# A change to a kernel

A Trainium2 kernel in raw Bass. Each change is traced through the code before it is run; then its result is given, and at the end why.

## The inputs

The reference program's inputs, by name, type and shape:

~~~text
x: float32 [6250, 128]
src: int32 [200000]
dst: int32 [200000]
edge_attr_16: float32 [200000, 16]
edge_weight: float32 [200000]
L0_gnn_w_q: float32 [128, 128]
L0_gnn_w_k: float32 [128, 128]
L0_gnn_w_v: float32 [128, 128]
L0_gnn_w_o: float32 [128, 128]
L0_gnn_b_o: float32 [128]
L1_gnn_W_rel: float32 [128, 128]
L1_gnn_b_rel: float32 [128]
L1_gnn_W_root: float32 [128, 128]
L2_gnn_W_self: float32 [2, 128, 128]
L2_gnn_b_self: float32 [2, 128]
L2_gnn_W_neigh: float32 [2, 128, 128]
L2_gnn_b_neigh: float32 [2, 128]
L2_gnn_layer_bias: float32 [2, 128]
L2_gnn_W_agg: float32 [128, 128]
L2_gnn_b_agg: float32 [128]
L3_gnn_W: float32 [4, 128, 32]
L3_gnn_a_l: float32 [4, 32, 1]
L3_gnn_a_r: float32 [4, 32, 1]
L3_gnn_bias: float32 [128]
~~~

## The kernel

This version passes the check below. Parts that the changes do not touch are left out, as marked.

~~~python
from contextlib import ExitStack
import concourse.bass as bass
from concourse import mybir
P = 128
N = 6250
E = 200000
D = 128
EDGE_ATTRS = 16
TILES = -(-E // P)
BLOCKS = -(-N // P)
GROUP = 7
GROUPS = BLOCKS // GROUP
# ... lines 13 to 15 left out
HEADS3, DH3 = 4, 32
SCALE0 = DH0 ** -0.5
EPS = 1e-5
SLOPE = 0.2
ROW3 = HEADS3 * (DH3 + 2)
BIG = 1e38
PAIRS = BLOCKS * P // 2
BPAIRS = P // 2
# ... lines 24 to 26 left out
HALVES2 = 2
HALF = SEG // HALVES2
# ... lines 29 to 31 left out
BATCH = 8
# ... lines 33 to 41 left out
BANK = 512
# ... lines 43 to 62 left out
WEIGHTED, SIGMOID, COUNTED = range(NSEG)
# ... lines 64 to 68 left out
WIN = 64
# ... lines 70 to 77 left out
HALVES = P // WIN
# ... lines 79 to 84 left out
TAB_KINDS = 3
T_SRC, T_CARRY, T_PLACE = range(TAB_KINDS)
SUB = 8
CLAIM = 32
HOTS = 2
assert ROUNDS3 * DEPTH == WINDOWS - 1 and HALVES * WIN == P and TCOLS3 * P >= WINDOWS * WIN
# ... lines 91 to 101 stand in the diff
ACT = mybir.ActivationFunctionType
AX = mybir.AxisListType.X
# ... lines 104 to 110 left out
def build(nc, x, src, dst, edge_attr, edge_weight, w, out):
    ctx = ExitStack()
    with ctx:
        def sb(name, shape, dt=F32):
            return ctx.enter_context(nc.sbuf_tensor(name, shape, dt))
        def sem(name):
            return ctx.enter_context(nc.semaphore(name))
        def dram(name, shape, dt=F32):
# ... lines 119 to 124 left out
        head_table = dram("head_table", [BLOCKS * P, ROW3])
        right_table = dram("right_table", [BLOCKS * P, HEADS3])
# ... lines 127 to 131 left out
        tab_d = dram("tab_d", [TCOLS3 * HALVES, P, TAB_KINDS, WIN])
        step_d = dram("step_d", [STEP_KINDS, TCOLS3 * P], I32)
        X = sb("X", [P, BLOCKS, D])
        ARENA = 20608
        field = sb("field", [P, ARENA + 2 * BLOCKS * D])
        arena = field[:, 0:ARENA]
        H2flat = field[:, ARENA:ARENA + BLOCKS * D]
        H = field[:, ARENA + BLOCKS * D:].rearrange("p (b f) -> p b f", f=D)
# ... lines 140 to 146 stand in the diff
        iota = sb("iota", [P, P])
        pidx = sb("pidx", [P, 1])
        ident = sb("ident", [P, P])
        ones = sb("ones", [P, P])
        epst = sb("epst", [P, 1])
        cnt = sb("cnt", [P, BLOCKS])
        inv_mean2 = sb("inv_mean2", [P, BLOCKS])
        W_NAMES = ("q", "k", "v", "o", "rel", "root", "self0", "self1", "neigh0", "neigh1", "agg", "heads", "left", "right")
        B_NAMES = ("o", "rel", "self0", "neigh0", "layer0", "self1", "neigh1", "layer1", "agg", "out")
        params = sb("params", [P, len(W_NAMES) + len(B_NAMES), D])
        w_all = params[:, 0:len(W_NAMES), :]
        W = {k: w_all[:, i, :] for i, k in enumerate(W_NAMES)}
        bias = {k: params[:, len(W_NAMES) + i, :] for i, k in enumerate(B_NAMES)}
# ... lines 160 to 180 left out
        before = sb("before", [P, 3, BLOCKS])
        first_edge = sb("first_edge", [P, BLOCKS], I32)
        w_lr = sb("w_lr", [P, 2 * HEADS3])
        right = sb("right", [P, BLOCKS, HEADS3])
# ... lines 185 to 204 left out
            def piece(n):
                at[0] += n
                assert at[0] <= base.shape[-1], (at[0], base.shape)
                return base[:, at[0] - n:at[0]]
            return piece
        piece = carve(arena)
        attr_stage = piece(6 * P * EDGE_ATTRS)
        TR = piece(TCOLS * FIELDS * P).rearrange("p (c k e) -> p c k e", k=FIELDS, e=P)
        piece = carve(H2flat)
# ... lines 214 to 218 left out
        piece = carve(arena)
# ... lines 220 to 228 left out
        HALF_COLS = BPAIRS * HALF
# ... lines 230 to 234 left out
        piece = carve(arena)
        piece((CRING - 1) * HALVES2 * HALF_COLS)
        src_t, dst_t, turned_t, dst_f = (piece(TCOLS3 * P) for _ in range(4))
        fin_vsT = piece(GROUP * D)
        piece(2 * BLOCKS)
        place_t = turned_t
# ... lines 241 to 251 stand in the diff
        rows3 = piece(ROWS3 * ROW3)
        rows = rows3.rearrange("p (t h f) -> p t h f", h=HEADS3, f=DH3 + 2)
        same_b = piece(P + 1)[0:WIN, :]
        flag_b = piece(4)[0:WIN, :]
        piece = carve(work[:, :, :].rearrange("p i f -> p (i f)"))
# ... lines 257 to 269 left out
        psum = ctx.enter_context(nc.psum_tensor("psum", [P, 8 * BANK], F32))
        ps = [psum[:, i * 2 * BANK:(i + 1) * 2 * BANK] for i in range(4)]
        banks = psum[:, 0:BANKS * BANK]
        build_banks = psum[:, 0:BUILD_BANKS * BANK]
        ps_tab = psum[:, TAB_BANK * BANK:TAB_BANK * BANK + FIELDS * CHUNK].rearrange("p (k s) -> p k s", k=FIELDS)
        ps_y0 = psum[:, TAB_BANK * BANK + FIELDS * CHUNK:TAB_BANK * BANK + FIELDS * CHUNK + D + 2]
        ps_y = [psum[:, i * BANK:i * BANK + D] for i in range(CRING)]
# ... lines 277 to 282 stand in the diff
        loaded_w = sem("loaded_w")
        consts = sem("consts")
# ... lines 285 to 291 left out
        norm_stats = sem("norm_stats")
        sqrt_loaded = sem("sqrt_loaded")
        norm_sum = sem("norm_sum")
        norm_root = sem("norm_root")
        norm_scaled = sem("norm_scaled")
        normed = sem("normed")
# ... lines 298 to 325 left out
        y_copied = sem("y_copied")
# ... lines 327 to 338 left out
        adj_loaded = [sem(f"adj_loaded{i}") for i in range(CRING)]
        h_staged = sem("h_staged")
        h_turned = sem("h_turned")
        hT_copied = sem("hT_copied")
# ... lines 343 to 346 left out
        block_sum = sem("block_sum")
        block_root = sem("block_root")
# ... lines 349 to 359 stand in the diff
        right_cleared = sem("right_cleared")
# ... lines 361 to 367 stand in the diff
        dst_filled = sem("dst_filled")
        pads_filled = sem("pads_filled")
# ... lines 370 to 390 left out
        tab_place_ready = sem("tab_place_ready")
        tab_stored = sem("tab_stored")
# ... lines 393 to 411 left out
        hot_ready = sem("hot_ready")
        seam_summed = sem("seam_summed")
# ... lines 414 to 419 stand in the diff
        rest = full_tiles - fullc * P
        tail = E - full_tiles * P
# ... lines 422 to 434 left out
        def one(t, b):
            return t[:, b, :] if isinstance(b, int) else t[:, bass.ds(b, 1), :].rearrange("p a f -> p (a f)")
# ... lines 437 to 443 left out
        LAYER_H = ((H2, H), (H, H2), (H2, H))
        NB = BLOCKS
# ... lines 446 to 454 left out
        def ring(layer, j, back=0):
            return (layer * NB + j - back) % CRING
# ... lines 457 to 468 left out
        def _(sp):
# ... lines 470 to 565 left out
            def load_blocks(layer):
                halves_d = adj[LAYER_SEG[layer] * HALVES2:(LAYER_SEG[layer] + 1) * HALVES2]
                def body(b, j, u):
# ... lines 569 to 571 left out
                    slot = ring(layer, j)
# ... lines 573 to 578 left out
                    for h, rows_d in enumerate(halves_d):
                        sp.dma_start(adj_in[slot][h],
                                     rows_d[:, at:at + HALF_COLS] if isinstance(b, int) else rows_d[:, bass.ds(at, HALF_COLS)])\
                            .then_inc(adj_loaded[slot], 16)
# ... lines 583 to 590 left out
            def load_tab(w, i):
                sp.dma_start(win_tab[:, i, :, :].rearrange("p k t -> p (k t)"),
                             tab_d[bass.ds(w, 1), :, :, :].rearrange("a p k t -> (a p) (k t)")).then_inc(tab_loaded[i], 16)
                sp.dma_start(win_step[0:1, i, :, :],
                             step_d.rearrange("(a k) s -> a k s", a=1)[:, :, bass.ds(w * WIN, WIN)]).then_inc(step_loaded[i], 16)
            def load_edges(w, i):
                sp.dma_start(win_dst[:, i, :], span_of(dst_pad, w, P + 2)).then_inc(edges_loaded[i], 16)
                sp.dma_start(win_logw[:, i, :], span_of(logw_pad, w, P)).then_inc(edges_loaded[i], 16)
# ... lines 599 to 618 stand in the diff
            def reload(k, i, ahead, inputs):
# ... lines 620 to 633 left out
            with sp.Fori(0, GROUPS - 1) as g:
                sp.wait_ge(out_ready, g + 1)
                sp.dma_start(out[0:(BLOCKS - GROUP) * P, :].rearrange("(g j p) f -> g p j f", p=P, j=GROUP)[bass.ds(g, 1), :, :, :]
                             .rearrange("a p j f -> (a p) j f"), grp_of(X, g)).then_inc(out_stored, 16)
# ... lines 638 to 643 left out
        def _(pool):
# ... lines 645 to 711 left out
            for half in range(HALVES):
                pp = slice(half * WIN, (half + 1) * WIN)
                for a_, t_, o_ in ((src_pad, src_t, 0), (dst_pad, dst_t, 1)):
                    pool.dma_start(t_[pp, :].bitcast(I32).rearrange("p (c e) -> p c e", e=P),
                                   strided(a_, half * WEDGES + o_, [P, WIN], [HALVES * WEDGES, TCOLS3], [1, P])).then_inc(tabs_loaded, 16)
            tab_w = tab_d.rearrange("(c h) e k t -> e c h k t", h=HALVES)
            def store_tab(kind, t):
                pool.dma_start(tab_w[:, :, :, kind, :].rearrange("e c h t -> e (c h) t"), t.rearrange("e (w t) -> e w t", t=WIN))\
                    .then_inc(tab_stored, 16)
# ... lines 721 to 730 left out
            pool.wait_ge(logw_stored, 16)
# ... lines 732 to 744 stand in the diff
            pool.wait_ge(dst0_loaded, 16)
            pool.wait_ge(right0_ready, 1)
            pool.wait_ge(right_stored, 16)
            for w_ in range(WINDOWS):
# ... lines 749 to 755 stand in the diff
                    if t % CLAIM == 0:
                        pool.wait_ge(row_added, k * ROWS3 + (i * WIN + min(t + CLAIM, n)))
                        pool.sem_inc(window_open, 1)
                    pool.indirect_dma_start(out=rows3[:, (i * WIN + t) * ROW3:(i * WIN + t + 1) * ROW3], out_offset=None, in_=head_table,
                                            in_offset=bass.IndirectOffsetOnAxis(ap=win_tab[:, i, T_SRC, t:t + 1].bitcast(I32), axis=0))\
                        .then_inc(rows_landed[i], 16)
            with pool.Fori(0, ROUNDS3) as k:
                for i in range(DEPTH):
                    gather_rows(k, i, WIN)
# ... lines 765 to 810 stand in the diff
            with act.Fori(0, GROUPS) as g:
                for j in range(GROUP):
                    b = bass.ds(g * GROUP + j, 1)
                    ins = act.activation(one(H, g * GROUP + j), one(X, g * GROUP + j),
                                         ACT.Relu, bias=shift0[:, b], scale=scale0[:, b])
                ins.then_inc(normed, 1)
            act.wait_ge(logits_ready, 5)
            act.activation(TR[:, :, F_SIG, :], LOGITS, ACT.Sigmoid).then_inc(sigmoid_ready, 1)
            act.activation(small[:, 3, 0:1], epst[:, 0:1], ACT.Sqrt).then_inc(sqrt_loaded, 1)
# ... lines 820 to 822 left out
            def take_tab(c):
# ... lines 824 to 828 left out
                act.copy(tab[:, VALUES - 2:, :], ps_tab).then_inc(step_tab_ready, 1)
# ... lines 830 to 832 left out
            def copy_pairs(c, n, summing):
# ... lines 834 to 837 left out
                for j in range(n):
                    half = j // ROUND % 2
                    if j % ROUND == 0:
                        _, word = nc.values_load_multi_w_load_instructions(
# ... lines 842 to 872 left out
            def finish():
                def turned(g):
# ... lines 875 to 879 left out
                for g in range(GROUPS):
                    act.wait_ge(fin_turned, 2 * g + 2)
                    act.copy(fin_vsT, ps[0][:, 0:GROUP * D]).then_inc(fin_turn_copied, 1)
# ... lines 883 to 885 left out
                    act.activation(small[:, 3, 0:GROUP], moments[:, :, 1], ACT.Sqrt, bias=epst[:, 0:1]).then_inc(block_root, GROUP)
                    act.wait_ge(block_scaled, (g + 1) * GROUP)
                    if g == 0:
                        act.wait_ge(y_copied, BLOCKS + DONE0)
                    for j in range(GROUP):
                        b = g * GROUP + j
                        ins = act.activation(H2[:, b, :], X[:, b, :], ACT.Relu, bias=small[:, 5, j:j + 1], scale=small[:, 4, j:j + 1])
                    ins.then_inc(block_normed, GROUP)
            def blocks_of(layer):
                source, target = LAYER_H[layer]
                lag = LAGS[layer]
                def stage_block(b, j):
                    if layer == L2B:
                        act.wait_ge(block_written, b + 1)
# ... lines 900 to 912 stand in the diff
                        act.activation(at[:, 8:9], at[:, 7:8], ACT.Sqrt, bias=epst[:, 0:1]).then_inc(block_root, 1)
                        act.wait_ge(block_scaled, m + (NB + 1))
                        act.activation(one(target, b - lag), one(X, b - lag), ACT.Relu, bias=at[:, 10:11], scale=at[:, 9:10])\
# ... lines 916 to 929 stand in the diff
                act.activation(score[0:n, :, :], score[0:n, :, :], ACT.Exp).then_inc(alphas_ready, 1)
            def copy_blocks(k, i, first, n):
# ... lines 932 to 934 left out
                for j in range(n):
                    if j % 4 == 0:
                        m = min(4, n - j)
                        _, bank = nc.values_load_multi_w_load_instructions(
                            win_step[0:1, i, S_PREV, j:j + m], engines=ACT_ONLY, min_val=0, max_val=(BANKS - 1) * BANK,
                            skip_runtime_bounds_check_because="a bank is one of BANKS by construction")
                        _, at = nc.values_load_multi_w_load_instructions(
                            win_step[0:1, i, S_BLOCK, j:j + m], engines=ACT_ONLY, min_val=0, max_val=(BLOCKS - 1) * AGG_W,
                            skip_runtime_bounds_check_because="a step's block is below BLOCKS by construction")
                    act.wait_ge(row_added, w * WIN + (j + ADDED3))
# ... lines 945 to 951 stand in the diff
                    copy_blocks(k, i, 0, WIN)
            weights(ROUNDS3, 0, LAST_TILES)
# ... lines 954 to 956 left out
            last_bank = (BLOCKS - 1) % BANKS * BANK
# ... lines 958 to 965 stand in the diff
                pe.sem_inc(half_summed[h], HALF0)
            pe.wait_ge(consts, CONSTS)
            pe.wait_ge(tiles_counted, 1)
            pe.matmul(ps[3][0:BCHUNKS, 0:1], tri[0:BCHUNKS, 0:BCHUNKS], tile_row[:, 0, CHUNK - 1:CHUNK], start=True, stop=True)\
                .then_inc(tiles_summed, 1)
            pe.wait_ge(tile_row_ready, 1)
            pe.transpose(ps[3][0:CHUNK, BANK:BANK + BCHUNKS], tile_row[:, 1, :], ident[0:BCHUNKS, 0:BCHUNKS]).then_inc(tile_row_turned, 1)
# ... lines 973 to 981 left out
            def sum_part(b, hi):
                h, at = half_of(hi)
                if hi == 0:
                    pe.wait_ge(y_copied, b + DONE0)
# ... lines 986 to 996 left out
            def add_steps(c, n, summing):
                slot = c % 2
# ... lines 999 to 1045 left out
            def blocks_of(layer):
                source = LAYER_H[layer][0]
                lag = LAGS[layer]
                def wait_source(hi):
                    if layer == L2B:
                        pe.wait_ge(block_written, hi + 1)
                    else:
                        pe.wait_ge(block_normed, layer * NB + hi + 1 + CRING)
                def sums(j, first, end):
                    slot = ring(layer, j)
                    for hi in range(first, end):
                        if j == 0:
                            wait_source(hi)
                        h, at = half_of(hi)
                        mm = pe.matmul(ps_y[slot], source[:, hi, :],
                                       adj_in[slot][h].rearrange("p (g c) -> p g c", c=HALF)[:, :, at:at + 2],
                                       start=(hi == 0), stop=(hi == NB - 1))
                    return mm
                def products_of(n, j):
                    back = ring(layer, j, 1)
                    pe.wait_ge(hT_copied, n + DONE0)
                    pe.wait_ge(yT_copied, n + YT0)
                    pe.wait_ge(o_taken, n)
                    if layer == L1:
                        pe.matmul(ps_o, yT[back], W["rel"], start=True, stop=False)
                        pe.matmul(ps_o, hT[back], W["root"], start=False, stop=True).then_inc(o_ready, 1)
                    else:
# ... lines 1073 to 1114 stand in the diff
                pe.matmul(ps[2][:, BANK:BANK + BLOCKS], ones[:, :], cnt[:, :], start=True, stop=True).then_inc(starts_summed, 1)
            def tables():
                flat = psum[:, :]
# ... lines 1118 to 1187 left out
            pe.wait_ge(y_copied, BLOCKS - 1 + DONE0)
            tables()
            for hi in range(NB):
                sum_part(BLOCKS - 1, hi)
# ... lines 1192 to 1203 stand in the diff
                w = k * DEPTH + i
                tiles = rows[:, i * WIN:i * WIN + n, :, DH3 + 1]
# ... lines 1206 to 1272 left out
        def _(dve):
            done = [0]
            class Chain:
                def __init__(self, per=0, g=None, first=0):
                    self.base, self.n, self.per, self.g = done[0] - per * first, 0, per, g
                def then(self, ins):
                    ins.then_inc(ve, 1)
                    self.n += 1
                    if self.g is None:
                        done[0] += 1
                        dve.wait_ge(ve, self.base + self.n)
                    else:
                        dve.wait_ge(ve, self.g * self.per + (self.base + self.n))
                def close(self, rounds=GROUPS):
                    assert self.n == self.per
                    done[0] += self.per * rounds
            def bc(a, n):
                return a.rearrange("p (j a) -> p j a", a=1).to_broadcast([P, a.shape[-1], n])
            def grp(t, g, w=D):
                return t[:, bass.ds(g * GROUP, GROUP), 0:w]
            def pg(i, w=D):
# ... lines 1294 to 1300 stand in the diff
            c.then(dve.memset(chunk_i[:, 1, :], int(PAD_DST)))
            c.then(dve.memset(TR[:, :, F_W, :], 0.0))
# ... lines 1303 to 1331 left out
            def stats_of(first, end):
                with dve.Fori(first, end) as g:
                    c = Chain(3, g, first)
                    for j in range(GROUP):
                        ins = dve.bn_stats(stats[:, j, :], X[:, bass.ds(g * GROUP + j, 1), :].rearrange("p a f -> p (a f)"))
# ... lines 1337 to 1522 left out
            def blocks_of(layer):
                source, target = LAYER_H[layer]
                lag = LAGS[layer]
                def normalise(c, m, at, b):
                    dve.wait_ge(block_normed, m + (NB + 1))
                    dve.sem_inc(norm_stats, 1)
                    c.then(dve.bn_stats(at[:, 0:6], one(X, b)))
                    dve.sem_inc(norm_stats, 1)
                    c.then(dve.bn_aggr(at[:, 6:8], at[:, 0:6]))
                    dve.sem_inc(block_sum, 1)
                    dve.wait_ge(block_root, m + (NB + 1))
                    c.then(dve.reciprocal(at[:, 9:10], at[:, 8:9]))
                    c.then(dve.scalar_tensor_tensor(out=at[:, 10:11], in0=at[:, 6:7], scalar=-1.0, in1=at[:, 9:10],
# ... lines 1536 to 1543 stand in the diff
                        dve.sem_inc(o_taken, 1)
                        c.then(dve.scalar_tensor_tensor(out=one(X, b), in0=lin[s], scalar=0.0, in1=one(X, b), op0=ALU.max, op1=ALU.add))
                        normalise(c, m, norm_b[s], b)
                    else:
                        c.then(dve.tensor_tensor(lin[s], ps_q, bsum[:, layer - L2A, :], ALU.add))
# ... lines 1549 to 1555 stand in the diff
                            c.then(dve.tensor_tensor(one(X, b), one(X, b), bias["agg"][:, :], ALU.add))
                def take_sums(c, n, b, s):
                    dve.wait_ge(y_summed, n + 1 + SUMMED0)
                    if layer == L1:
                        c.then(dve.tensor_copy(yT[s], ps_y[s]))
                    else:
# ... lines 1562 to 1568 stand in the diff
                        c = Chain()
                    elif j == CRING:
                        held[:] = [Chain(PER, u, 1)]
                        c = held[0]
# ... lines 1573 to 1580 stand in the diff
                        c.close(NB // CRING - 1)
# ... lines 1582 to 1596 left out
                    c.then(dve.tensor_tensor(W[k_][:, :], W[k_][:, :], W["heads"][:, :], ALU.mult))
# ... lines 1598 to 1613 left out
            def finish():
# ... lines 1615 to 1641 left out
                def sums(g):
                    at = slice(g * GROUP, (g + 1) * GROUP)
                    dve.wait_ge(fin_products, 2 * g + 2)
                    c.then(dve.tensor_tensor(X[:, at, :], X[:, at, :], pg(1), ALU.add))
                    dve.sem_inc(fin_out_taken, 1)
                    c.then(dve.tensor_tensor(X[:, at, :], X[:, at, :], rowbc(bias["o"][:, :]), ALU.add))
                    for j in range(GROUP):
                        ins = dve.bn_stats(stats[:, j, :], X[:, g * GROUP + j, :])
                    c.then(ins)
                    for j in range(GROUP):
                        ins = dve.bn_aggr(moments[:, j, :], stats[:, j, :])
                    c.then(ins)
                    dve.sem_inc(block_sum, GROUP)
                def scale(g):
                    dve.wait_ge(block_root, (g + 1) * GROUP)
                    if g > 0:
                        dve.wait_ge(block_normed, g * GROUP + CRING)
# ... lines 1659 to 1671 left out
            shift_places()
# ... lines 1673 to 1715 stand in the diff
            dve.wait_ge(right0_loaded, 16 * WINDOWS)
            def softmax(c, k, i, n, first=False):
# ... lines 1718 to 1729 left out
                for h in range(HEADS3):
                    ins = dve.tensor_tensor_scan(er[:, h, :], same[:, 0:P], right_w[:, :, h], initial[:, h:h + 1], ALU.mult, ALU.add)
# ... lines 1732 to 1735 left out
                for j, f in ((1, 0), (2, 2), (4, 1), (5, 3)):
                    ins = dve.tensor_scalar(carry[0:n, j, :], flag_b[0:n, f:f + 1].to_broadcast([n, HEADS3]), 0.5, 2 * BIG,
# ... lines 1738 to 1747 left out
                def forward(source):
                    for h in range(HEADS3):
                        at = slice(h * P, (h + 1) * P)
                        ins = dve.tensor_tensor_scan(fwd_f[0:n, at], keep[:, at], source[0:n, at], -BIG, ALU.min, ALU.max)
# ... lines 1752 to 1863 left out
~~~

## The check

Each version is built for the chip and then run in the instruction-level simulator with its race detector on. The run must end, and the outputs must be finite and agree with the reference within bounds. A version can fail by a data race, a semaphore race, a deadlock, NaN or inf, wrong values, a read of memory that it has not written, or a refusal by the build. The simulator fills memory that was never written with NaN and refuses most reads of bytes that still belong to an earlier tile.

## Change 1, to the kernel above

~~~diff
--- before.py
+++ after.py
@@ -91,11 +91,10 @@
 assert (TCOLS3 * HALVES - 1) * WEDGES + WSLOTS + 2 <= min(PADN, RIGHT_N + 2)
 PAD_DST = 20000.0
 assert GROUPS * GROUP == BLOCKS and TILES <= TCOLS * P
-AGG2, HEADS = range(2)
-PASSES = 2
 L1, L2A, L2B = range(3)
 LAYER_SEG = (COUNTED, WEIGHTED, WEIGHTED)
-LAGS = (1, 1, 1)
+LAGS = (1, 1, 2)
+PARTS_AT = (BLOCKS // 4, BLOCKS // 2, 3 * BLOCKS // 4)
 LAYERS = 3
 CRING = 3
 ALU = mybir.AluOpType
@@ -140,7 +139,7 @@
         Y = field[:, ARENA - 2 * BLOCKS:ARENA + BLOCKS * D].rearrange("p (b f) -> p b f", f=D + 2)
         H2 = H2flat.rearrange("p (b f) -> p b f", f=D)
         work = sb("work", [P, 4, GROUP * D])
-        stage, turned, cen = (work[:, i, :].rearrange("p (j f) -> p j f", f=D) for i in range(3))
+        cen = work[:, 2, :].rearrange("p (j f) -> p j f", f=D)
         small = sb("small", [P, 8, GROUP * HEADS0])
         stats = sb("stats", [P, GROUP, 6])
         moments = sb("moments", [P, GROUP, 2])
@@ -241,11 +240,12 @@
         piece = carve(arena)
         adj_in = [[piece(HALF_COLS) for _ in range(HALVES2)] for _ in range(CRING)]
         piece = carve(work[:, :, :].rearrange("p i f -> p (i f)"))
-        h_stage, yT, hT, lin = ([piece(D) for _ in range(CRING)] for _ in range(4))
+        h_stage, yT, hT, lin, agg_in, agg_T, head_in, head_T = ([piece(D) for _ in range(CRING)] for _ in range(8))
         norm_b = [small[:, i, 0:12] for i in range(CRING)]
         head_score = small[:, 0, 0:GROUP * HEADS0]
         piece = carve(arena)
-        HT = piece(BLOCKS * ROW3).rearrange("p (b h f) -> p b h f", h=HEADS3, f=DH3 + 2)
+        piece(CRING * HALVES2 * HALF_COLS)
+        head_rows = [piece(ROW3).rearrange("p (h f) -> p h f", h=HEADS3) for _ in range(CRING)]
         piece = carve(field[:, :])
         AGGX = piece((BLOCKS + 1) * AGG_W)
         AGG = AGGX[:, AGG_W:].rearrange("p (b f) -> p b f", f=AGG_W)
@@ -277,6 +277,9 @@
         ps_t = psum[:, 3 * BANK:3 * BANK + D]
         ps_q = psum[:, 5 * BANK:5 * BANK + D]
         ps_o = psum[:, 6 * BANK:6 * BANK + D]
+        ps_aggT, ps_headT = (psum[:, 4 * BANK + i * D:4 * BANK + (i + 1) * D] for i in range(2))
+        ps_agg, ps_head = (psum[:, 7 * BANK + i * D:7 * BANK + (i + 1) * D] for i in range(2))
+        ps_lr = psum[:, 7 * BANK + 2 * D:7 * BANK + 2 * D + 2 * HEADS3].rearrange("p (k h) -> p k h", k=2)
         loaded_x = sem("loaded_x")
         loaded_edges = sem("loaded_edges")
         loaded_attr = [sem(f"loaded_attr{i}") for i in range(5)]
@@ -349,11 +352,12 @@
         block_scaled = sem("block_scaled")
         block_normed = sem("block_normed")
         block_written = sem("block_written")
-        lin_staged = sem("lin_staged")
-        lin_transposed = sem("lin_transposed")
-        lin_turned = sem("lin_turned")
-        lin_product = sem("lin_product")
-        lin_used = sem("lin_used")
+        agg_turned = sem("agg_turned")
+        agg_taken = sem("agg_taken")
+        agg_summed = sem("agg_summed")
+        head_turned = sem("head_turned")
+        head_taken = sem("head_taken")
+        head_summed = sem("head_summed")
         out_stored = sem("out_stored")
         out_ready = sem("out_ready")
         zeroed = sem("zeroed")
@@ -361,7 +365,6 @@
         cnt_ready = sem("cnt_ready")
         starts_summed = sem("starts_summed")
         starts_ready = sem("starts_ready")
-        head_values = sem("head_values")
         heads_ready = sem("heads_ready")
         heads_stored = sem("heads_stored")
         right_stored = sem("right_stored")
@@ -414,6 +417,7 @@
         row_added = sem("row_added")
         block_copied = sem("block_copied")
         ADDED0, COPIED0, SUMMED0, YT0, DONE0, HALF0 = ROUND, BUILD_BANKS - 3, CRING, CRING, 1, 1
+        STORED0 = 16 * CRING
         ADDED3, COPIED3 = ROWS3 - BLOCKS + 1, 2
         full_tiles = E // P
         fullc = full_tiles // P
@@ -599,20 +603,17 @@
             def load_right(w, i):
                 sp.dma_start(win_right[:, i, :, :].rearrange("p e h -> p (e h)"),
                              right_span(w)).then_inc(right_loaded[i], 16)
+            sp.wait_ge(heads_ready, BLOCKS)
+            sp.dma_start(right_table.rearrange("(b p) h -> p b h", p=P), right[:, :, :]).then_inc(right_stored, 16)
+            sp.wait_ge(tab_place_ready, 1)
+            sp.dma_start(tab_d.rearrange("(c h) e k t -> e c h k t", h=HALVES)[:, :, :, T_PLACE, :].rearrange("e c h t -> e (c h) t"),
+                         place_t.rearrange("e (w t) -> e w t", t=WIN)).then_inc(tab_stored, 16)
             sp.wait_ge(tab_stored, 16 * TAB_KINDS)
             sp.wait_ge(steps_stored, 16)
             sp.wait_ge(logw_stored, 16)
             for w_ in range(DEPTH):
                 load_tab(w_, w_)
-            heads_d = head_table.rearrange("(g j p) f -> g p j f", p=P, j=GROUP)
-            with sp.Fori(0, GROUPS) as g:
-                sp.wait_ge(heads_ready, g + 1)
-                sp.dma_start(heads_d[bass.ds(g, 1), :, :, :].rearrange("a p j f -> (a p) j f"),
-                             HT[:, bass.ds(g * GROUP, GROUP), :, :].rearrange("p j h f -> p j (h f)")).then_inc(heads_stored, 16)
-            sp.wait_ge(heads_ready, GROUPS)
-            sp.dma_start(right_table.rearrange("(b p) h -> p b h", p=P), right[:, :, :]).then_inc(right_stored, 16)
             sp.wait_ge(right_scattered, 16 * BLOCKS)
-            sp.wait_ge(lin_used, GROUPS * PASSES + 1)
             for w_ in range(DEPTH):
                 load_edges(w_, w_)
                 load_right(w_, w_)
@@ -732,13 +733,10 @@
             for c in range(TCOLS3):
                 pool.indirect_dma_start(out=place_rows[:, c, :], out_offset=None, in_=dst_rows,
                                         in_offset=bass.IndirectOffsetOnAxis(ap=step_u_i[:, c:c + 1], axis=0)).then_inc(place_landed, 16)
-            pool.wait_ge(tab_place_ready, 1)
-            store_tab(T_PLACE, place_t[:, :])
             pool.wait_ge(right_cleared, 16)
             pool.wait_ge(starts_ready, 1)
             for b in range(BLOCKS):
-                if b % GROUP == 0:
-                    pool.wait_ge(heads_ready, b // GROUP + 1)
+                pool.wait_ge(heads_ready, b + 1)
                 pool.indirect_dma_start(out=right_edges, out_offset=bass.IndirectOffsetOnAxis(ap=first_edge[:, b:b + 1], axis=0),
                                         in_=right[:, b, :], in_offset=None, bounds_check=RIGHT_N - 1, oob_is_err=False)\
                     .then_inc(right_scattered, 16)
@@ -749,7 +747,7 @@
                 pool.indirect_dma_start(out=right0[:, w_, :], out_offset=None, in_=right_table,
                                         in_offset=bass.IndirectOffsetOnAxis(ap=dst0[:, w_:w_ + 1], axis=0),
                                         bounds_check=BLOCKS * P - 1, oob_is_err=False).then_inc(right0_loaded, 16)
-            pool.wait_ge(heads_stored, 16 * GROUPS)
+            pool.wait_ge(heads_stored, STORED0 + 16 * BLOCKS)
             def gather_rows(k, i, n):
                 pool.wait_ge(tab_loaded[i], k * 16 + 16)
                 for t in range(n):
@@ -765,46 +763,11 @@
             gather_rows(ROUNDS3, 0, LAST_TILES)
         @block.scalar
         def _(act):
-            for s in (lin_staged, lin_turned, hT_copied, y_copied):
+            for s in (hT_copied, y_copied):
                 act.sem_inc(s, DONE0)
+            act.sem_inc(heads_stored, STORED0)
             act.sem_inc(pair_copied, COPIED0)
             act.sem_inc(block_normed, CRING)
-            def root_of(g):
-                act.wait_ge(norm_sum, g + (GROUPS + 1))
-                act.activation(small[:, 3, 0:GROUP], moments[:, :, 1], ACT.Sqrt, bias=epst[:, 0:1]).then_inc(norm_root, 1)
-            def normalise(g):
-                act.wait_ge(norm_scaled, g + (GROUPS + 1))
-                for j in range(GROUP):
-                    ins = act.activation(one(H, g * GROUP + j), one(X, g * GROUP + j), ACT.Relu,
-                                         bias=small[:, 5, j:j + 1], scale=small[:, 4, j:j + 1])
-                ins.then_inc(normed, 1)
-            def stage_group(g, p, ready, base):
-                act.wait_ge(ready, g + (base + 1) if p == HEADS else g * GROUP + (base + GROUP))
-                act.wait_ge(lin_transposed, g + (GROUPS * p + 1))
-                at = g * GROUP
-                src_ = H[:, at:at + GROUP, 0:D] if isinstance(g, int) else H[:, bass.ds(at, GROUP), 0:D]
-                act.copy(stage, src_).then_inc(lin_staged, 1)
-            def copy_turned(g, p):
-                act.wait_ge(lin_transposed, g + (GROUPS * p + 2))
-                act.wait_ge(lin_product, g + (GROUPS * p + 1))
-                act.copy(turned.rearrange("p j f -> p (j f)"), ps[0][:, 0:GROUP * D]).then_inc(lin_turned, 1)
-            def turn_agg2():
-                stage_group(0, AGG2, block_written, NB)
-                copy_turned(0, AGG2)
-                stage_group(1, AGG2, block_written, NB)
-                with act.Fori(0, GROUPS - 2) as g:
-                    copy_turned(g + 1, AGG2)
-                    stage_group(g + 2, AGG2, block_written, NB)
-                    root_of(g)
-                    normalise(g)
-                copy_turned(GROUPS - 1, AGG2)
-                for g in (GROUPS - 2, GROUPS - 1):
-                    root_of(g)
-                    normalise(g)
-            def turn_heads():
-                with act.Fori(0, GROUPS) as g:
-                    stage_group(g, HEADS, normed, GROUPS)
-                    copy_turned(g, HEADS)
             act.wait_ge(norm_sum, GROUPS)
             act.activation(root0, moments0[:, :, 1], ACT.Sqrt, bias=epst[:, 0:1]).then_inc(norm_root, GROUPS)
             act.wait_ge(norm_scaled, GROUPS)
@@ -900,13 +863,35 @@
                     else:
                         act.wait_ge(block_normed, b + (layer * NB + 1 + CRING))
                     act.copy(h_stage[ring(layer, j)], one(source, b)).then_inc(h_staged, 1)
+                def take_agg(m, slot):
+                    act.wait_ge(agg_turned, m + 1)
+                    act.copy(agg_T[slot], ps_aggT).then_inc(agg_taken, 1)
+                def take_head(m, slot):
+                    act.wait_ge(head_turned, m + 1)
+                    act.copy(head_T[slot], ps_headT).then_inc(head_taken, 1)
+                def normalise(m, slot):
+                    at = norm_b[slot]
+                    act.wait_ge(norm_sum, m + (GROUPS + 1))
+                    act.activation(at[:, 8:9], at[:, 7:8], ACT.Sqrt, bias=epst[:, 0:1]).then_inc(norm_root, 1)
+                    act.wait_ge(norm_scaled, m + (GROUPS + 1))
+                    act.activation(head_in[slot], one(X, m), ACT.Relu, bias=at[:, 10:11], scale=at[:, 9:10]).then_inc(normed, 1)
+                def store_head(m, slot):
+                    act.wait_ge(heads_ready, m + 1)
+                    act.wait_ge(heads_stored, m * 16 + STORED0)
+                    rows_d = head_table.rearrange("(b p) f -> b p f", p=P)
+                    act.dma_start(rows_d[m, :, :] if isinstance(m, int) else rows_d[bass.ds(m, 1), :, :].rearrange("a p f -> (a p) f"),
+                                  head_rows[slot].rearrange("p h f -> p (h f)")).then_inc(heads_stored, 16)
                 def body(b, j, u):
                     n = b + layer * NB
                     if j == 0:
                         stage_block(0, 0)
+                    if layer == L2B and 2 <= j <= NB + 1:
+                        take_head(b - 2, ring(layer, j, 2))
                     if j < NB:
                         act.wait_ge(h_turned, n + 1)
                         act.copy(hT[ring(layer, j)], ps_t).then_inc(hT_copied, 1)
+                    if layer == L2B and 1 <= j <= NB:
+                        take_agg(b - 1, ring(layer, j, 1))
                     if layer == L1 and lag <= j:
                         m, at = n - lag, norm_b[ring(layer, j, lag)]
                         act.wait_ge(block_sum, m + (NB + 1))
@@ -916,14 +901,14 @@
                             .then_inc(block_normed, 1)
                     if j + 1 < NB:
                         stage_block(b + 1, j + 1)
+                    if layer == L2B and 1 <= j <= NB:
+                        normalise(b - 1, ring(layer, j, 1))
+                    if layer == L2B and 2 <= j <= NB + 1:
+                        store_head(b - 2, ring(layer, j, 2))
                 over_blocks(act, layer, body)
             finish()
             for layer in range(LAYERS):
                 blocks_of(layer)
-            act.wait_ge(hT_copied, LAYERS * NB + DONE0)
-            act.wait_ge(block_written, 2 * NB)
-            turn_agg2()
-            turn_heads()
             def weights(k, i, n):
                 w = k * DEPTH + i
                 act.wait_ge(exponents_ready, w + 1)
@@ -945,7 +930,7 @@
                     act.wait_ge(block_copied, w * WIN + (j + COPIED3))
                     act.copy(AGGX[:, bass.ds(at[j % 4], AGG_W)], banks[:, bass.ds(bank[j % 4], AGG_W)]).then_inc(block_copied, 1)
             act.sem_inc(block_copied, COPIED3)
-            act.wait_ge(lin_used, GROUPS * PASSES + 1)
+            act.wait_ge(heads_ready, BLOCKS)
             with act.Fori(0, ROUNDS3) as k:
                 for i in range(DEPTH):
                     weights(k, i, WIN)
@@ -958,8 +943,6 @@
             act.copy(AGG[:, BLOCKS - 1, :], banks[:, last_bank:last_bank + AGG_W]).then_inc(block_copied, 1)
         @block.tensor
         def _(pe):
-            for s in (lin_transposed, lin_product):
-                pe.sem_inc(s, 1)
             pe.sem_inc(step_added, ADDED0)
             pe.sem_inc(y_summed, SUMMED0)
             for h in range(HALVES2):
@@ -1073,42 +1056,56 @@
                         i = layer - L2A
                         pe.matmul(ps_q, hT[back], W[f"self{i}"], start=True, stop=True)
                         pe.matmul(ps_o, yT[back], W[f"neigh{i}"], start=True, stop=True).then_inc(o_ready, 1)
+                def turn_agg(m, slot):
+                    pe.wait_ge(block_written, m + (NB + 1))
+                    if not (isinstance(m, int) and m == 0):
+                        pe.wait_ge(agg_taken, m)
+                    pe.transpose(ps_aggT, agg_in[slot], ident[:, :]).then_inc(agg_turned, 1)
+                def sum_agg(m, slot):
+                    pe.wait_ge(agg_taken, m + 1)
+                    pe.wait_ge(norm_sum, m + GROUPS)
+                    pe.matmul(ps_agg, agg_T[slot], W["agg"], start=True, stop=True).then_inc(agg_summed, 1)
+                def turn_head(m, slot):
+                    pe.wait_ge(normed, m + (GROUPS + 1))
+                    if not (isinstance(m, int) and m == 0):
+                        pe.wait_ge(head_taken, m)
+                    pe.transpose(ps_headT, head_in[slot], ident[:, :]).then_inc(head_turned, 1)
+                def sum_head(m, slot):
+                    pe.wait_ge(head_taken, m + 1)
+                    if not (isinstance(m, int) and m == 0):
+                        pe.wait_ge(heads_ready, m)
+                    pe.matmul(ps_head, head_T[slot], W["heads"], start=True, stop=True)
+                    pe.matmul(ps_lr.rearrange("p k h -> p (k h)"), head_T[slot], w_lr[:, :], start=True, stop=True).then_inc(head_summed, 1)
                 def body(b, j, u):
                     n = b + layer * NB
                     slot = ring(layer, j)
+                    at = PARTS_AT if layer == L2B else (NB // 2, NB // 2, NB // 2)
                     if j < NB:
                         pe.wait_ge(adj_loaded[slot], u * (16 * HALVES2) + 16 * HALVES2 * ((layer * NB + j % CRING) // CRING + 1))
                         pe.wait_ge(yT_copied, n + 1)
-                        sums(j, 0, NB // 2)
+                        sums(j, 0, at[0])
                     if 1 <= j <= NB:
                         products_of(n, j)
+                    if layer == L2B and 2 <= j <= NB + 1:
+                        turn_head(b - 2, ring(layer, j, 2))
                     if j < NB:
+                        if at[1] > at[0]:
+                            sums(j, at[0], at[1])
                         pe.wait_ge(h_staged, n + 1)
                         pe.wait_ge(hT_copied, n + DONE0)
                         pe.transpose(ps_t, h_stage[slot], ident[:, :]).then_inc(h_turned, 1)
-                        mm = sums(j, NB // 2, NB)
+                    if layer == L2B and 1 <= j <= NB:
+                        turn_agg(b - 1, ring(layer, j, 1))
+                    if layer == L2B and 2 <= j <= NB + 1:
+                        sum_head(b - 2, ring(layer, j, 2))
+                    if j < NB and at[2] > at[1]:
+                        sums(j, at[1], at[2])
+                    if layer == L2B and 1 <= j <= NB:
+                        sum_agg(b - 1, ring(layer, j, 1))
+                    if j < NB:
+                        mm = sums(j, at[2], NB)
                         mm.then_inc(y_summed, 1)
                 over_blocks(pe, layer, body)
-            def transposes(g, p):
-                pe.wait_ge(lin_staged, g + (GROUPS * p + 2))
-                pe.wait_ge(lin_turned, g + (GROUPS * p + 1))
-                for j in range(GROUP):
-                    mm = pe.transpose(ps[0][:, j * D:(j + 1) * D], stage[:, j, :], ident[:, :])
-                mm.then_inc(lin_transposed, 1)
-            def products(g, p, weights):
-                pe.wait_ge(lin_turned, g + (GROUPS * p + 2))
-                pe.wait_ge(lin_used, g + (GROUPS * p + 1))
-                for i, m in enumerate(weights):
-                    n = m.shape[-1]
-                    for j in range(GROUP):
-                        mm = pe.matmul(ps[1 + i][:, j * n:(j + 1) * n], turned[:, j, :], m[:, :], start=True, stop=True)
-                    if p == HEADS and i == 0:
-                        mm.then_inc(head_values, 1)
-                mm.then_inc(lin_product, 1)
-            def linear(p, weights):
-                with pe.Fori(0, GROUPS) as g:
-                    transposes(g, p)
-                    products(g, p, weights)
             def starts():
                 pe.wait_ge(cnt_ready, 1)
                 pe.matmul(ps[2][:, 0:BLOCKS], tri[:, :], cnt[:, :], start=True, stop=True)
@@ -1192,12 +1189,11 @@
             finish()
             starts()
             for layer in range(LAYERS):
+                if layer == L2B:
+                    pe.wait_ge(starts_ready, 1)
                 blocks_of(layer)
             places()
-            linear(AGG2, [W["agg"]])
-            pe.wait_ge(starts_ready, 1)
-            linear(HEADS, [W["heads"], w_lr])
-            pe.wait_ge(lin_used, GROUPS * PASSES + 1)
+            pe.wait_ge(heads_ready, BLOCKS)
             pe.sem_inc(row_added, ADDED3)
             pe.matmul(banks[:, 0:2], zero_b[:, :], zero_b[:, 0:2], start=True, stop=True, skip_group_check=True)
             def turn_window(k, i, n):
@@ -1294,7 +1290,6 @@
                 return ps[i][:, 0:GROUP * w].rearrange("p (j f) -> p j f", f=w)
             def rowbc(t):
                 return t.rearrange("p (a f) -> p a f", a=1).to_broadcast([P, GROUP, D])
-            dve.sem_inc(lin_used, 1)
             dve.sem_inc(yT_copied, YT0)
             dve.sem_inc(o_taken, DONE0)
             c = Chain()
@@ -1536,8 +1531,8 @@
                                                     op0=ALU.mult, op1=ALU.mult))
                     dve.sem_inc(block_scaled, 1)
                 def output(c, n, b, j):
-                    s = ring(layer, j, lag)
-                    m = n - lag
+                    s = ring(layer, j, 1)
+                    m = n - 1
                     dve.wait_ge(o_ready, m + 1)
                     if layer == L1:
                         c.then(dve.tensor_tensor(lin[s], ps_o, bias["rel"][:, :], ALU.add))
@@ -1549,7 +1544,7 @@
                         c.then(dve.scalar_tensor_tensor(out=lin[s], in0=ps_o, scalar=col(inv_mean2, b), in1=lin[s],
                                                         op0=ALU.mult, op1=ALU.add))
                         dve.sem_inc(o_taken, 1)
-                        c.then(dve.scalar_tensor_tensor(out=one(target, b), in0=lin[s], scalar=SLOPE, in1=lin[s],
+                        c.then(dve.scalar_tensor_tensor(out=agg_in[s] if layer == L2B else one(target, b), in0=lin[s], scalar=SLOPE, in1=lin[s],
                                                         op0=ALU.mult, op1=ALU.max))
                         dve.sem_inc(block_written, 1)
                         if layer == L2A:
@@ -1562,7 +1557,33 @@
                         dve.wait_ge(hT_copied, n + 1 + DONE0)
                         c.then(dve.tensor_tensor(yT[s], ps_y[s], hT[s], ALU.add))
                     dve.sem_inc(yT_copied, 1)
-                PER = CRING * {L1: 6 + 1, L2A: 4 + 1, L2B: 3 + 1}[layer]
+                def agg(c, m, at):
+                    dve.wait_ge(agg_summed, m + 1)
+                    dve.wait_ge(normed, m + (GROUPS + 1 - CRING))
+                    c.then(dve.tensor_tensor(one(X, m), one(X, m), ps_agg, ALU.add))
+                    dve.sem_inc(norm_stats, 1)
+                    c.then(dve.bn_stats(at[:, 0:6], one(X, m)))
+                    dve.sem_inc(norm_stats, 1)
+                    c.then(dve.bn_aggr(at[:, 6:8], at[:, 0:6]))
+                    dve.sem_inc(norm_sum, 1)
+                    dve.wait_ge(norm_root, m + (GROUPS + 1))
+                    c.then(dve.reciprocal(at[:, 9:10], at[:, 8:9]))
+                    c.then(dve.scalar_tensor_tensor(out=at[:, 10:11], in0=at[:, 6:7], scalar=-1.0, in1=at[:, 9:10],
+                                                    op0=ALU.mult, op1=ALU.mult))
+                    dve.sem_inc(norm_scaled, 1)
+                def heads(c, m, slot):
+                    dve.wait_ge(head_summed, m + 1)
+                    dve.wait_ge(heads_stored, m * 16 + (STORED0 + 16 - 16 * CRING))
+                    c.then(dve.tensor_copy(head_rows[slot][:, :, 0:DH3], ps_head.rearrange("p (h f) -> p h f", f=DH3)))
+                    c.then(dve.tensor_copy(head_rows[slot][:, :, DH3 + 1], ps_lr[:, 0, :]))
+                    c.then(dve.tensor_copy(one(right, m), ps_lr[:, 1, :]))
+                    dve.sem_inc(heads_ready, 1)
+                    c.then(dve.tensor_tensor(one(X, m), one(X, m), bias["out"][:, :], ALU.add))
+                if layer == L2B:
+                    c0 = Chain()
+                    for rows_ in head_rows:
+                        c0.then(dve.memset(rows_[:, :, DH3:DH3 + 1], 1.0))
+                PER = CRING * {L1: 6 + 1, L2A: 4 + 1, L2B: 3 + 4 + 5 + 1}[layer]
                 held = []
                 def body(b, j, u):
                     if isinstance(u, int):
@@ -1573,8 +1594,12 @@
                     else:
                         c = held[0]
                     n = b + layer * NB
-                    if lag <= j:
-                        output(c, n, b - lag, j)
+                    if 1 <= j <= NB:
+                        output(c, n, b - 1, j)
+                    if layer == L2B and 2 <= j <= NB + 1:
+                        heads(c, b - 2, ring(layer, j, 2))
+                    if layer == L2B and 1 <= j <= NB:
+                        agg(c, b - 1, norm_b[ring(layer, j, 1)])
                     if j < NB:
                         take_sums(c, n, b, ring(layer, j))
                     if not isinstance(u, int) and j == 2 * CRING - 1:
@@ -1673,43 +1698,6 @@
             for layer in range(LAYERS):
                 blocks_of(layer)
             places()
-            def products(p, g):
-                dve.wait_ge(lin_product, g + (GROUPS * p + 2))
-            with dve.Fori(0, GROUPS) as g:
-                c = Chain(5, g)
-                products(AGG2, g)
-                c.then(dve.tensor_tensor(grp(X, g), grp(X, g), pg(1), ALU.add))
-                dve.sem_inc(lin_used, 1)
-                for j in range(GROUP):
-                    ins = dve.bn_stats(stats[:, j, :], X[:, bass.ds(g * GROUP + j, 1), :].rearrange("p a f -> p (a f)"))
-                c.then(ins)
-                dve.sem_inc(norm_stats, 1)
-                for j in range(GROUP):
-                    ins = dve.bn_aggr(moments[:, j, :], stats[:, j, :])
-                c.then(ins)
-                dve.sem_inc(norm_sum, 1)
-                dve.wait_ge(norm_root, g + (GROUPS + 1))
-                dve.wait_ge(normed, g + GROUPS)
-                c.then(dve.reciprocal(small[:, 4, 0:GROUP], small[:, 3, 0:GROUP]))
-                c.then(dve.scalar_tensor_tensor(out=small[:, 5, 0:GROUP], in0=moments[:, :, 0], scalar=-1.0,
-                                                in1=small[:, 4, 0:GROUP], op0=ALU.mult, op1=ALU.mult))
-                dve.sem_inc(norm_scaled, 1)
-            c.close()
-            c = Chain()
-            c.then(dve.memset(HT[:, :, :, DH3:DH3 + 1], 1.0))
-            with dve.Fori(0, GROUPS) as g:
-                c = Chain(4, g)
-                dve.wait_ge(head_values, g + 1)
-                ht = HT[:, bass.ds(g * GROUP, GROUP), :, :]
-                c.then(dve.tensor_copy(ht[:, :, :, 0:DH3], pg(1).rearrange("p j (h f) -> p j h f", f=DH3)))
-                products(HEADS, g)
-                lr = ps[2][:, 0:GROUP * 2 * HEADS3].rearrange("p (j k h) -> p j k h", k=2, h=HEADS3)
-                c.then(dve.tensor_copy(ht[:, :, :, DH3 + 1], lr[:, :, 0, :]))
-                c.then(dve.tensor_copy(right[:, bass.ds(g * GROUP, GROUP), :], lr[:, :, 1, :]))
-                dve.sem_inc(heads_ready, 1)
-                dve.sem_inc(lin_used, 1)
-                c.then(dve.tensor_tensor(grp(X, g), grp(X, g), rowbc(bias["out"][:, :]), ALU.add))
-            c.close()
             c = Chain()
             c.then(dve.memset(chain_out[:, :, :], -BIG))
             c.then(dve.memset(keep_b[:, HEADS3 * P:], -BIG))
~~~

### Trace

1. The hunks in order.
- Constants: AGG2, HEADS and PASSES go, `LAGS = (1, 1, 2)`, `PARTS_AT` = (12, 24, 36).
- `stage` and `turned` go.
- `work` is carved into eight lists of three.
- `HT` becomes `head_rows`, three slots in the arena.
- PSUM names are added in banks 4 and 7.
- The `lin_*` semaphores and `head_values` become `agg_*` and `head_*`. `STORED0` = 48.
- SP: the right_table store and the T_PLACE store move, and the `lin_used` wait goes.
- Pool: waits `heads_ready` per block.
- ACT, PE and DVE: the AGG2 and HEADS passes fold into layer L2B's block loop.

2. Space. `work` takes 8*3*128 = 3072 of 4*7*128 = 3584 floats. BLOCKS is 49 and ROW3 is 4*34 = 136, so `head_rows` needs 408 floats behind the adjacency ring. `piece` asserts the bound. HALF's value is left out, so the exact offset is not shown.

3. What did those arena bytes hold? `dst_f` and `fin_vsT` start behind two ring slots, so they may meet `head_rows`. The `fin_vsT` readers are in `finish()`, before the layers, and DVE's memset of the ones column follows two layers of handshakes with PE. Whether some left-out name survives there cannot be seen.

4. Trip counts. The Fori takes j = 3, 4, 5 with u = 1..15, then come j = 48, 49, 50. DVE per step: output 3, heads 4, agg 5, take_sums 1, in all 13. PER says 3+4+5+1, so `assert self.n == self.per` holds. `output` now uses 1 instead of `lag`, so the last output is at j = 49 and the last `heads` at j = 50, as `2 <= j <= NB + 1` says. `over_blocks` is left out; it presumably runs to NB+lag.

5. Can the new waits form a cycle? Take j = 10.
- PE: sums 0..11, products(9), turn_head(8), sums, h transpose, turn_agg(9), sum_head(8), sums, sum_agg(9), sums.
- `turn_head(8)` needs `normed` 16, from ACT's trip 9 after DVE agg(8), which needs PE's sum_agg(8) of trip 9. All are earlier.
- `turn_agg(9)` needs DVE output(9), which needs only o_ready of this trip.
- ACT: take_head(8), hT, take_agg(9), stage, normalise(9), store_head(8). DVE: output(9), heads(8), agg(9), take_sums(10). Each waits on a PE step already reachable.
- At j = 1, `agg_taken` and `norm_sum >= GROUPS` are met without new work. At j = 50, only turn_head(48), sum_head(48), heads(48) and store_head(48) remain. No cycle.

6. Counts on the norm semaphores. The first norm leaves `norm_sum`, `norm_root`, `normed` at 7 (`norm_root` by `then_inc(norm_root, GROUPS)`). DVE agg(m) waits `normed` m+5, which is normalise(m-3), the last reader of that `norm_b` slot. ACT waits m+8, which is agg(m). They agree.

7. Ring slots. `head_rows`: heads(m) waits 16m+16. Store m-3 ends at 48+16(m-2) = 16m+16, exact. `store_head` waits 48+16m before issuing, so two stores never share the count in flight. `agg_in` is rewritten by output(m) after DVE agg(m-3), behind `agg_summed`. `head_in` is rewritten after ACT's take_head(m-3). `agg_T` and `head_T` follow from PE having passed the later transposes. No slot is reused early.

8. `act.sem_inc(heads_stored, STORED0)` on a DMA semaphore. The Trainium skill's DMA page advises that a DMA semaphore be 0 at first DMA use. Here the 48 is added first, and the first DMA issues only after ACT's wait for 48. The arithmetic is unambiguous; a builder refusal cannot be shown from the text.

9. PSUM bytes. `ps_aggT` and `ps_headT` are disjoint in bank 4. `ps_agg` (0..127), `ps_head` (128..255) and `ps_lr` (256..263) are disjoint in bank 7. Each matmul is a lone start/stop group, so a cleared bit harms no sum. Rewrites wait on `agg_taken`, `head_taken`, `norm_sum` or `heads_ready` for the same bytes.

10. Same bank, different bytes? In trip 10 PE issues sum_agg(9) into bank 7 after sum_head(8). Its waits are agg_taken 10 and norm_sum 16, the latter being agg(8). DVE's heads(8), which reads `ps_head`, comes after agg(8), so nothing orders that read against the write. Likewise turn_agg(9) writes bank 4 with no wait on take_head(8). The Trainium skill's PSUM page calls overlapping access of one bank and quadrant a collision. Twelve fp32 matmuls of 128 columns lie between in each case, leaving a reader time to finish, so an actual overlap is possible only when the reader is late. The build's `ps_y0` and `ps_tab` also share one bank, though their full ordering is left out. This stays open.

11. `starts_ready` before L2B protects bank 4, where `starts()` wrote. Could DVE produce it only after the layers? `ps_q` is written in bank 5 in L2A, where `starts()` also wrote, which suggests the DVE read is earlier; the line is left out.

12. After the layers. SP stores `right` after 49 `heads_ready`. `place_t` is stored after `tab_place_ready`. Pool writes `rows3` only after `heads_stored` 48+784 and `tab_loaded`, which follows `tab_stored` 48. PE now enters the window phase with `heads_ready` already met. Whether `places()` on PE waits for DVE's last bank-7 read is unseen.

13. X. agg(m) adds, ACT reads after `norm_scaled`, and heads(m) adds the out bias after `head_summed`, which follows `normed`. H is no longer the L2B target, and `turn_head` reads `head_in` instead.

14. Weighing. Counts, slots and order close. The riskiest access is sum_agg's write into bank 7 beside DVE's read of `ps_head`. The bytes are kept apart by `ps_agg, ps_head = ...`, and the matmuls between give time. The forecast is a pass, with a bank conflict as the main alternative.

Verdict before the run: it passes the check (chance of passing: 66 in 100).

### Result

The version failed with a data race.

~~~text
PsumBankConflict: PSUM bank conflict (core 0): PE WRITE(psum) and the earlier Activation READ(psum) both use PSUM bank 4, partitions 0-31, and nothing orders them: the earlier instruction is Activation instruction #5335 and engine PE is only synchronized with Activation instructions through #5334.
Prior Instruction I-5958 : ACT TensorCopy wait:S[head_turned]>=1 out=[dt.float32@work_set+2944:[[3584, 128], [1, 128]]] in=[dt.float32@psum_set+2176:[[4096, 128], [1, 128]]]  update:S[head_taken]++1
Current Instruction I-16111 :  PE Matmult wait:S[agg_taken]>=1 out=[dt.float32@psum_set+2048:[[4096, 128], [1, 128]]] in=[dt.float32@ident_set:[[128, 128], [1, 128]], dt.float32@work_set+1536:[[3584, 128], [1, 128]]] start_tensor_calc=True stop_tensor_calc=True is_transpose=True tile_size=(128, 128) tile_position=(0, 0)  update:S[agg_turned]++1
~~~

## Trying a fix

Step 10 found it: `turn_agg(1)`, writing 2048 (`ps_aggT`) after `agg_taken` 1, lacks order against `take_head(0)`'s bank 4 read at 2176 (`ps_headT`). `sum_agg` likewise lacks `heads(m - 1)` in bank 7; whether `places()` could meet `heads(48)` there is unseen.

~~~diff
--- before.py
+++ after.py
@@ -1061,8 +1061,11 @@
                     if not (isinstance(m, int) and m == 0):
                         pe.wait_ge(agg_taken, m)
+                        pe.wait_ge(head_taken, m)
                     pe.transpose(ps_aggT, agg_in[slot], ident[:, :]).then_inc(agg_turned, 1)
                 def sum_agg(m, slot):
                     pe.wait_ge(agg_taken, m + 1)
                     pe.wait_ge(norm_sum, m + GROUPS)
+                    if not (isinstance(m, int) and m == 0):
+                        pe.wait_ge(heads_ready, m)
                     pe.matmul(ps_agg, agg_T[slot], W["agg"], start=True, stop=True).then_inc(agg_summed, 1)
                 def turn_head(m, slot):
@@ -1193,6 +1196,6 @@
                     pe.wait_ge(starts_ready, 1)
                 blocks_of(layer)
+            pe.wait_ge(heads_ready, BLOCKS)
             places()
-            pe.wait_ge(heads_ready, BLOCKS)
             pe.sem_inc(row_added, ADDED3)
             pe.matmul(banks[:, 0:2], zero_b[:, :], zero_b[:, 0:2], start=True, stop=True, skip_group_check=True)
~~~

`head_taken` m counts `take_head(m - 1)`, and `heads_ready` m counts `heads(m - 1)`. PE issues `turn_head(m - 1)` and `sum_head(m - 1)` before the respective new waits, so no cycle appears. The opposite bank orders already hold through `agg_taken` and `normed`. The remaining risk is a hidden fault: `head_rows` may share arena bytes with `dst_f`, whose uses are left out, or a window-phase access lost its order. A pass is more likely than not. Chance of passing: 73 in 100.

The patched version stopped with an error in the simulator.

~~~text
RuntimeError: Attempt to update semaphore #221 tab_stored but it's being used by a software dma
~~~

### A second try, on top of the first

The first fault is gone and a second one that it hid now shows: the bank conflict does not recur, and the simulator stops on an update of semaphore 221, `tab_stored`. The message does not name the updating instruction. Pool's `store_tab` increments `tab_stored` through software DMAs. The change moved the `T_PLACE` store to SP, whose hardware-generated DMA now also does `.then_inc(tab_stored, 16)`; that is the only printed update of it from another queue. A repair has to bring all 16 * `TAB_KINDS` = 48 increments from Pool. The old position, before the scatter loop, would hold the per-block scatters until `tab_place_ready`. After that loop the store delays none of them, needs no new semaphore, and leaves SP's wait for 48 unchanged. `right_stored` and `heads_stored` have no software DMA in the printed lines.

~~~diff
--- before.py
+++ after.py
@@ -606,7 +606,4 @@
             sp.wait_ge(heads_ready, BLOCKS)
             sp.dma_start(right_table.rearrange("(b p) h -> p b h", p=P), right[:, :, :]).then_inc(right_stored, 16)
-            sp.wait_ge(tab_place_ready, 1)
-            sp.dma_start(tab_d.rearrange("(c h) e k t -> e c h k t", h=HALVES)[:, :, :, T_PLACE, :].rearrange("e c h t -> e (c h) t"),
-                         place_t.rearrange("e (w t) -> e w t", t=WIN)).then_inc(tab_stored, 16)
             sp.wait_ge(tab_stored, 16 * TAB_KINDS)
             sp.wait_ge(steps_stored, 16)
@@ -741,4 +738,6 @@
                                         in_=right[:, b, :], in_offset=None, bounds_check=RIGHT_N - 1, oob_is_err=False)\
                     .then_inc(right_scattered, 16)
+            pool.wait_ge(tab_place_ready, 1)
+            store_tab(T_PLACE, place_t[:, :])
             pool.wait_ge(dst0_loaded, 16)
             pool.wait_ge(right0_ready, 1)
~~~

Every printed increment of `tab_stored` is again a Pool DMA. The scatters need only `heads_ready`, which L2B gives before DVE's `places()`, and Pool has issued its `place_rows` gathers before them, so waiting for `tab_place_ready` afterwards should close no cycle. SP stores `right` before it waits for 48. The total stays 48. What remains is the window phase, which this run has likely not reached: an order that the removed `lin_used` waits gave may be missing there. Chance of passing: 77 in 100.

The patched version passed the check.

The pass confirms the combined patch, not run on a chip: PE now waits for the readers, and Pool alone updates `tab_stored`. Pool's `right0` gathers now queue behind `tab_place_ready`. No run tested the `sum_agg` wait alone. Moving the wait before `places()` guesses at left-out lines, may be unneeded and gives up overlap with `heads(48)`. "A repair has to bring all" is false: a separate semaphore for SP's store would also keep the two kinds of DMA apart. "The scatters need only `heads_ready`" is false too: Pool also waits for `right_cleared` and `starts_ready` before them.

## Why change 1 failed

The deciding rule is the Trainium skill's PSUM page's: accesses by two engines need ordering by bank and quadrant, not by address. Before the change the `lin_turned` and `lin_used` waits put PE's next write of a bank behind the earlier reader.

The second rule is the simulator's, as its message and the last pass suggest: a semaphore that a software DMA uses takes no update from a hardware-generated one. The message names no updater; SP's store is inferred from the printed lines. Before the change, Pool's `store_tab` made all printed increments of `tab_stored`.

On a chip, by that page, a TensorE write overlapping a ScalarE read raises `PSUM_COLLISION` even at disjoint columns, and readers mostly get wrong data. It strikes when the copy is late; not run.

The trace in hindsight. Step 10 found the reported pair, "turn_agg(9) writes bank 4 with no wait on take_head(8)", and cited the right page. It then discounted the pair because "Twelve fp32 matmuls of 128 columns lie between in each case". Elapsed work orders nothing, since PE's sums do not wait for that copy.

The count also fails at j = 49. Every `sums` call there is under `j < NB`, so `turn_agg(48)` follows `turn_head(47)` and `sum_agg(48)` follows `sum_head(47)` with no matmul between. Only j = 10 was followed for this pair. Step 14 repeated the timing argument and forecast a pass; its "Counts, slots and order close" is false for the order.

Step 9 ordered the rewrites of equal bytes rightly, but that does not settle a bank. Step 5 was also loose at j = 1: `turn_agg(0)` skips its `agg_taken` wait, but `sum_agg(0)` waits for `agg_taken` 1, which needs `take_agg(0)` of that trip; no cycle follows. Its list for j = 50 also leaves out ACT's `take_head(48)`.

The second gap of step 10, `sum_agg` beside DVE's read of `ps_head`, was real by the same rule. The patched version closes it with `pe.wait_ge(heads_ready, m)`; no run shows it failing.

Step 12 counted `tab_stored` to 48 without remarking that SP and Pool both increment it. The count was right, but the second run stopped on that semaphore. The patched version returns the store to Pool, behind the scatters.

To carry over. When new PSUM tiles share a bank, list for each access, read or write, the last access by each other engine to any tile in that bank on the same 32-partition quadrants, and name the wait that orders the two, at the loop's drained last trips too. Matmuls in between are no such wait. When a DMA moves to another engine, check also who else updates its semaphore.
